# Audio tower: convolutions, importance pooling, attention and routed experts

A Trainium2 kernel in raw Bass, and a series of changes to it. Each change is traced through the code, then its result is given.

The kernel runs five phases: `conv_phase`, `importance_phase`, `pool_phase`, `attention_phase` and `ffn_phase`. In each phase the engines run their lists of stages through `pipeline`, which peels the first and last trips and loops over the rest with an unroll of two. Many working buffers in SBUF have two slots picked by `lo % 2`, and matmul results go to the eight banks of `ps`. Semaphores order the engines: `filled[stage]` counts finished matmul groups, a counter per stage counts the copies out of PSUM, and waits such as `i - 1` at `lo >= 2` guard the reuse of a slot. In attention, keys and values are shared by the 16 heads, and the scale `rq` of each query head is applied inside the exponential.

## The inputs

The reference program's inputs, by name, type and shape:

~~~text
x: float32 [64, 1, 10240]
L0_tok_conv0_w: float32 [128, 1, 10]
L0_tok_conv0_b: float32 [128]
L0_tok_conv1_w: float32 [128, 128, 8]
L0_tok_conv1_b: float32 [128]
L0_tok_conv2_w: float32 [128, 128, 4]
L0_tok_conv2_b: float32 [128]
L0_tok_conv3_w: float32 [128, 128, 4]
L0_tok_conv3_b: float32 [128]
L0_tok_n0_w: float32 [128]
L0_tok_n0_b: float32 [128]
L0_tok_n1_w: float32 [128]
L0_tok_n1_b: float32 [128]
L0_tok_n2_w: float32 [128]
L0_tok_n2_b: float32 [128]
L0_tok_n3_w: float32 [128]
L0_tok_n3_b: float32 [128]
L0_tok_n4_w: float32 [128]
L0_tok_n4_b: float32 [128]
L0_tok_mlp_w1: float32 [128, 512]
L0_tok_mlp_b1: float32 [512]
L0_tok_mlp_w2: float32 [512, 512]
L0_tok_mlp_b2: float32 [512]
L0_tok_mlp_w3: float32 [512, 1]
L0_tok_mlp_b3: float32 [1]
L0_attn_wq: float32 [1024, 64]
L0_attn_wkv: float32 [128, 64]
L0_attn_wo: float32 [64, 1024]
L0_attn_q_norm_w: float32 [64]
L0_attn_k_norm_w: float32 [64]
L0_ffn_gamma: float32 [64]
L0_ffn_beta: float32 [64]
L0_ffn_Wr: float32 [64, 8]
L0_ffn_br: float32 [8]
L0_ffn_W1: float32 [8, 64, 128]
L0_ffn_b1: float32 [8, 128]
L0_ffn_W2: float32 [8, 128, 64]
L0_ffn_b2: float32 [8, 64]
~~~

## The kernel

This version passes the check below. Parts that the changes do not touch are left out, as marked.

~~~python
from contextlib import ExitStack
import numpy as np
import concourse.bass as bass
from concourse import mybir
F32 = mybir.dt.float32
BF16 = mybir.dt.bfloat16
U32 = mybir.dt.uint32
ALU = mybir.AluOpType
ACT = mybir.ActivationFunctionType
AX_X = mybir.AxisListType.X
B = 64
L = 10240
C = 128
K0, ST0, PAD0 = 10, 5, 3
T0, T1, T2, T3 = 2048, 512, 256, 128
TN = T3 // 2
DMLP = 512
NH, DH = 16, 64
E, HID = 8, 128
EPS = 1e-5
EPS_RMS = 1.1920929e-07
PAIRS = B // 2
QUADS = B // 4
KR = K0 + 1
NG = 8
GR = NG * KR
GC = T0 // NG
PH0 = T1 + 1
CONSTS = [("ident", 128), ("cmat", 128), ("ones127", 128), ("gmask", 128), ("blkones", 128), ("tri", 128),
          ("stri", 128), ("ones", 128), ("mask", 128), ("iota", 64), ("cap", 64), ("ropec", 64), ("ropes", 64),
          ("iota8", 8)]
PARAMS = ["b1", "b2", "b3", "g0", "g1", "g2", "g3", "g4", "e0", "e1", "e2", "e3", "e4"]
# ... lines 33 to 38 left out
def pipeline(eng, count, stages, unroll=2):
    deepest = max(lag for _, lag in stages)
    first = deepest + 1 + (-(deepest + 1)) % unroll
    end = count - (count - first) % unroll
    def peeled(n):
        for f, lag in stages:
            if 0 <= n - lag < count:
                f(n - lag, n - lag)
    for n in range(first):
        peeled(n)
    with eng.Fori(first // unroll, end // unroll) as r:
        for u in range(unroll):
            for f, lag in stages:
                f(r * unroll + (u - lag), first + u - lag)
    for n in range(end, count + deepest):
        peeled(n)
# ... lines 55 to 68 left out
ORDER_CONV = [("conv1a", 2, "ya"), ("hT", 5, "aux"), ("conv0a0", 1, "y0a"), ("conv0a1", 1, "y0b"),
# ... lines 70 to 72 left out
ORDER_MLP = [("m10", 0, "z0"), ("m20", 1, "w0"), ("m11", 0, "z1"), ("m21", 1, "w1"), ("m12", 0, "z0"),
             ("m22", 1, "w2"), ("m13", 0, "z1"), ("m23", 1, "w3"), ("m3", 2, "imp")]
ORDER_POOL = [("pool", 0, "p"), ("poolT", 1, "t")]
ORDER_ATT = [("q0", 1, "m0"), ("sc0", 2, "sa"), ("q1", 1, "m1"), ("pt0", 3, "p0"), ("pt1", 3, "p1"),
# ... lines 77 to 79 left out
ORDER_ROUTE = [("xt", 1, "a"), ("lg", 2, "b")]
ORDER_EXP = [("w10", 0, "h0"), ("w27", 1, "y")] + [
    s for e in range(1, E) for s in ((f"w1{e}", 0, f"h{e % 2}"), (f"w2{e - 1}", 0, "y"))]
def stand_alone(ve, V):
    ve.tensor_copy(V["carrier"][:, 1:2], V["carrier"][:, 0:1])
def audio_tower(nc, A, out):
    const_at, n_const = offsets(CONSTS)
    with ExitStack() as ctx:
        def sb(name, shape, dt=F32):
            return ctx.enter_context(nc.sbuf_tensor(name, shape, dt))
        def sem(name):
            return ctx.enter_context(nc.semaphore(name))
        ps = ctx.enter_context(nc.psum_tensor("ps", [128, 8, 512], F32))
        const = sb("const", [128, n_const])
        K = {name: const[:, a:a + n] for name, (a, n) in const_at.items()}
        par = sb("par", [128, len(PARAMS)])
        P_ = {name: par[:, n:n + 1] for n, name in enumerate(PARAMS)}
# ... lines 97 to 129 left out
        with nc.Block() as block:
# ... lines 131 to 142 left out
            def _(ve):
# ... lines 144 to 153 left out
                ve.tensor_copy(identb[:], K["ident"]).then_inc(su_v, 1)
                ve.tensor_copy(maskb[:], K["mask"].unsqueeze(1).to_broadcast([128, 4, 128])).then_inc(su_v, 1)
                ve.wait_ge(ld_conv, 16)
                ve.tensor_reduce(wmean[:], w123[:], AX_X, ALU.add).then_inc(su_v, 1)
                ve.wait_ge(su_v, 8)
                ve.tensor_scalar(wmean[:], wmean[:], 1.0 / C, None, ALU.mult).then_inc(su_v, 1)
                ve.wait_ge(su_v, 9)
                ve.tensor_tensor(w123[:], w123[:], wmean[:].unsqueeze(2).to_broadcast([128, 16, C]),
# ... lines 162 to 166 left out
                ve.wait_ge(su_p, 3)
                ve.tensor_tensor(gram[:], ps[0:GR, 2, 0:GR], K["gmask"][0:GR, 0:GR], ALU.mult).then_inc(su_v, 1)
                ve.wait_ge(ld_late, 13 * 16)
                ve.scalar_tensor_tensor(out=wqk[:], in0=qkw[:, 0:DH], scalar=float(DH) ** -0.5,
                                        in1=qkw[:, DH:2 * DH], op0=ALU.mult, op1=ALU.mult).then_inc(su_v, 1)
                ve.wait_ge(su_v, 14)
            @block.tensor
            def _(pe):
                pe.wait_ge(ld_const, 48)
                pe.wait_ge(su_v, 5)
                pe.transpose(ps[:, 0, 0:GR], w0[:, NG, :], K["ident"][0:GR, 0:GR]).then_inc(su_p, 1)
                pe.matmul(ps[:, 1, 0:3], K["cmat"], par[:, 0:3], start=True, stop=True).then_inc(su_p, 1)
                pe.wait_ge(su_v, 11)
                pe.matmul(ps[0:GR, 2, 0:GR], w0t[:], w0t[:], start=True, stop=True).then_inc(su_p, 1)
        V = dict(carrier=carrier, ps=ps, K=K, P=P_, w0=w0, w123=w123, gram=gram, bcen=bcen, epsc=epsc, mw1=mw1, mw2=mw2, mcol=mcol,
                 cs=cs, mv=mv, rstd=rstd, wqkv=wqkv, wo=wo, wqk=wqk, identb=identb, maskb=maskb, fcol=fcol, fwr=fwr,
                 fbr=fbr, fw1=fw1, fb1=fb1, fw2=fw2, fb2=fb2)
        with ExitStack() as tok:
            V["hT"] = tok.enter_context(nc.sbuf_tensor("hT", [128, B * C], F32))
            with ExitStack() as mlp:
                V["h3"] = mlp.enter_context(nc.sbuf_tensor("h3", [128, B * T3], F32))
                early = tok.enter_context(ExitStack())
                numbers = []
                def early_sem(name):
                    handle = early.enter_context(nc.semaphore(name))
# ... lines 192 to 195 left out
            V["h4"] = tok.enter_context(nc.sbuf_tensor("h4", [128, B, TN], F32))
# ... lines 197 to 204 left out
def conv_phase(nc, A, V, sem):
# ... lines 206 to 208 left out
    with ExitStack() as ctx:
        def sb(name, shape, dt=F32):
            return ctx.enter_context(nc.sbuf_tensor(name, shape, dt))
# ... lines 212 to 220 left out
        NORMS = ("1a", "1b", "2", "3")
        WIDTH = {"1a": T1, "1b": T1, "2": 2 * T2, "3": 2 * T3}
        BIAS = {"1a": 0, "1b": 0, "2": 1, "3": 2}
# ... lines 224 to 247 left out
        YB = {"1a": ps[:, 4, :], "1b": ps[:, 5, :], "2": ps[:, 4, :], "3": ps[:, 7, 0:2 * T3]}
        with nc.Block() as block:
            @block.sync
            def _(sp):
                def load(i, lo):
                    if lo >= 2:
                        sp.wait_ge(s_xs, i - 1)
                    sp.dma_start(x8[:, lo % 2, :], A["x8"][bass.ds(i * GR, GR), :]).then_inc(ld_x[lo % 2], 16)
                pipeline(sp, PAIRS, [(load, 0)])
            @block.tensor
            def _(pe):
                def bank_free(stage, i, lo):
                    p = prev(stage, i, lo)
                    if p:
                        pe.wait_ge(read[p[0]], p[1] + 1)
# ... lines 263 to 274 left out
                    def f(i, lo):
                        bank_free(stage, i, lo)
                        pe.wait_ge(s_xs, i + 1)
                        for q in (2 * half, 2 * half + 1):
                            for g in range(2):
                                last = pe.matmul(ps[:, q, g * GC:(g + 1) * GC], w0[:, 2 * q + g, :],
                                                 xs[:, lo % 2, row * GC:(row + 1) * GC], start=True, stop=True)
                        last.then_inc(filled[stage], 1)
# ... lines 283 to 307 left out
                    def f(i, lo):
                        bank_free("var" + s, i, lo)
                        pe.wait_ge(s_sq[s], i + 1)
                        pe.matmul(ps[:, 6, 0:WIDTH[s]], K["ones127"], sq[s][:], start=True,
                                  stop=True).then_inc(filled["var" + s], 1)
# ... lines 313 to 330 left out
                    def f(i, lo):
                        ac.wait_ge(filled[stage], i + 1)
                        if lo >= 2:
                            ac.wait_ge(filled["conv1" + "ab"[row]], i - 1)
                        o = h0[:, lo % 2, row, 2 * half * PH0:2 * (half + 1) * PH0].rearrange(
                            "p (q t) -> p q t", q=2)[:, :, 1 - half:1 - half + T1]
                        ac.activation(o, ps[:, 2 * half:2 * half + 2, :], ACT.Relu, bias=P_["e0"],
                                      scale=P_["g0"]).then_inc(s_h0[stage], 1)
                    return f
                def square(s, stage):
                    def f(i, lo):
                        ac.wait_ge(filled[stage], i + 1)
                        if lo >= 1:
                            ac.wait_ge(filled["var" + s], i)
                        ac.activation(sq[s][:], YB[s], ACT.Square, bias=bcen[:, BIAS[s]:BIAS[s] + 1]
                                      ).then_inc(s_sq[s], 1)
                    return f
                def rsqrt(s):
                    def f(i, lo):
                        ac.wait_ge(filled["var" + s], i + 1)
                        ac.activation(lnv[s][:], ps[:, 6, 0:WIDTH[s]], ACT.Ln, bias=epsc[:, 0:1]
                                      ).then_inc(s_ln[s], 1)
                        if lo >= 1:
                            ac.wait_ge(s_yn[s], i)
                        ac.wait_ge(s_ln[s], i + 1)
                        ac.activation(rs[s][:], lnv[s][:], ACT.Exp, scale=-0.5).then_inc(s_rs[s], 1)
# ... lines 357 to 399 left out
            def _(ve):
                def keep_t(i, lo):
                    ve.wait_ge(filled["hT"], i + 1)
                    ve.tensor_copy(hT[:, bass.ds(i * (2 * C), 2 * C)], ps[:, 7, 0:2 * C]).then_inc(s_hT, 1)
                def keep(i, lo):
                    ve.wait_ge(s_act["3"], i + 1)
                    ve.tensor_copy(h3[:, bass.ds(i * (2 * T3), 2 * T3)],
                                   h3s[:, lo % 2, :, :].rearrange("p r t -> p (r t)")).then_inc(s_keep, 1)
                def product(i, lo):
                    ve.wait_ge(filled["statu"], i + 1)
                    if lo >= 1:
                        ve.wait_ge(filled["statv"], i)
                    ve.tensor_tensor(gx[:], ps[0:GR, 7, :], x8[:, lo % 2, :], ALU.mult).then_inc(s_gx, 1)
                def scaled(i, lo):
                    ve.wait_ge(s_r0, i + 1)
                    if lo >= 2:
                        ve.wait_ge(filled["conv0b1"], i - 1)
                    ve.tensor_tensor(xs[:, lo % 2, :], x8[:, lo % 2, :], r0[:], ALU.mult).then_inc(s_xs, 1)
                def norm(s):
                    def f(i, lo):
                        ve.wait_ge(s_rs[s], i + 1)
                        if lo >= 1:
                            ve.wait_ge(s_act[s], i)
                        ve.scalar_tensor_tensor(out=yn[s][:], in0=YB[s], scalar=bcen[:, BIAS[s]:BIAS[s] + 1],
                                                in1=rs[s][:], op0=ALU.add, op1=ALU.mult).then_inc(s_yn[s], 1)
                    return f
                pipeline(ve, PAIRS, [(keep_t, 5), (keep, 5), (product, 0), (norm("1a"), 2), (scaled, 0),
                                     (norm("1b"), 2), (norm("2"), 3), (norm("3"), 4)])
            @block.gpsimd
            def _(po):
                def pad0(row):
                    def f(i, lo):
                        po.wait_ge(s_h0["conv0" + "ab"[row] + "0"], i + 1)
                        po.wait_ge(s_h0["conv0" + "ab"[row] + "1"], i + 1)
                        h = h0[:, lo % 2, row, :]
                        for to, frm in ((0, 1), (PH0, 3 * PH0), (3 * PH0 - 1, PH0 - 1), (4 * PH0 - 1, 4 * PH0 - 2)):
                            e = h[:, frm:frm + 1]
                            last = po.tensor_tensor(h[:, to:to + 1], e, K["ones"][:, 0:1], ALU.mult)
                        last.then_inc(s_pad0[row], 1)
                    return f
                def pad1(i, lo):
                    po.wait_ge(s_act["1a"], i + 1)
                    po.wait_ge(s_act["1b"], i + 1)
                    one = K["ones"][:, 0:2].unsqueeze(2)
                    front, back = h1[:, lo % 2, :, 1:2], h1[:, lo % 2, :, T1:T1 + 1]
                    po.tensor_tensor(h1[:, lo % 2, :, 0:1], front, one, ALU.mult)
                    po.tensor_tensor(h1[:, lo % 2, :, T1 + 1:T1 + 2], back, one, ALU.mult).then_inc(s_pad1, 1)
                def pad2(i, lo):
                    po.wait_ge(s_act["2"], i + 1)
                    one = K["ones"][:, 0:2].unsqueeze(2)
                    front, back = h2[:, lo % 2, :, 1:2], h2[:, lo % 2, :, T2:T2 + 1]
                    po.tensor_tensor(h2[:, lo % 2, :, 0:1], front, one, ALU.mult)
                    po.tensor_tensor(h2[:, lo % 2, :, T2 + 1:T2 + 2], back, one, ALU.mult).then_inc(s_pad2, 1)
                pipeline(po, PAIRS, [(pad0(0), 1), (pad0(1), 1), (pad1, 2), (pad2, 3)])
def importance_phase(nc, V, sem):
    ps, K, h3, cs = V["ps"], V["K"], V["h3"], V["cs"]
    mw1, mw2, mcol = V["mw1"], V["mw2"], V["mcol"]
    NT = 4 * T3
    prev = previous(ORDER_MLP, QUADS)
    with ExitStack() as ctx:
        def sb(name, shape, dt=F32):
            return ctx.enter_context(nc.sbuf_tensor(name, shape, dt))
# ... lines 462 to 471 left out
        with nc.Block() as block:
            @block.tensor
            def _(pe):
                def layer1(m):
                    def f(i, lo):
                        p = prev(f"m1{m}", i, lo)
                        if p:
                            pe.wait_ge(read[p[0]], p[1] + 1)
                        pe.matmul(ps[:, m % 2, :], mw1[:, m * 128:(m + 1) * 128], h3[:, bass.ds(i * NT, NT)],
                                  start=True, stop=True).then_inc(filled[f"m1{m}"], 1)
# ... lines 482 to 504 left out
                pe.wait_ge(s_imp, 1)
                pe.matmul(ps[:, 0, 0:B], K["ones"], imp[:], start=True, stop=True).then_inc(s_tot, 1)
                pe.wait_ge(s_imp, 3)
                pe.matmul(ps[:, 1, 0:B], K["stri"], impn[:], start=True, stop=True)
# ... lines 509 to 512 left out
                    def f(i, lo):
                        ac.wait_ge(filled[f"m1{m}"], i + 1)
                        if lo >= 2:
                            ac.wait_ge(filled["m23"], i - 1)
                        ac.activation(z1[:, lo % 2, m, :], ps[:, m % 2, :], ACT.Gelu,
                                      bias=mcol[:, m:m + 1]).then_inc(s_z1[m], 1)
                    return f
                def gelu2(m):
                    def f(i, lo):
                        ac.wait_ge(filled[f"m2{m}"], i + 1)
                        if lo >= 2:
                            ac.wait_ge(filled["m3"], i - 1)
                        ac.activation(z2[:, lo % 2, m, :], ps[:, 2 + m, :], ACT.Gelu,
                                      bias=mcol[:, 4 + m:5 + m]).then_inc(s_z2[m], 1)
# ... lines 527 to 532 left out
            def _(ve):
# ... lines 534 to 538 left out
                ve.scalar_tensor_tensor(out=impn[:], in0=imp[:], scalar=float(TN), in1=rtot[:], op0=ALU.mult,
                                        op1=ALU.mult).then_inc(s_imp, 1)
                ve.wait_ge(s_tot, 2)
                ve.tensor_copy(cs[:], ps[:, 1, 0:2 * B].rearrange("p (k b) -> p k b", k=2)).then_inc(s_cum, 1)
                ve.wait_ge(s_cum, 1)
def pool_phase(nc, V, sem):
# ... lines 545 to 547 left out
    with ExitStack() as ctx:
        def sb(name, shape, dt=F32):
            return ctx.enter_context(nc.sbuf_tensor(name, shape, dt))
        part = sb("part", [128, 4, TN])
        wm = sb("wm", [128, 2, 384])
        st = sb("pst", [128, 6])
        pm = sb("pm", [128, 2, 2])
        lr = sb("plr", [128, 1])
        pr = sb("pr", [128, 2])
        xh = sb("xh", [128, 2, C])
        st4 = sb("pst4", [128, 2, 6])
        mvs = sb("pmvs", [128, 2, 2])
        lrs = sb("plrs", [128, B])
        filled = {s: sem("pf_" + s) for s, _, _ in ORDER_POOL}
        s_zero, s_part, s_wm, s_st, s_pm, s_lr, s_pr = (sem("p_" + n) for n in
                                                         ("zero", "part", "wm", "st", "pm", "lr", "pr"))
        s_xh, s_h4, s_st4, s_mv, s_all = (sem("p_" + n) for n in ("xh", "h4", "st4", "mv", "all"))
        read = {"pool": s_xh, "poolT": s_h4}
        with nc.Block() as block:
            @block.tensor
            def _(pe):
# ... lines 569 to 577 left out
                def pool_t(i, lo):
# ... lines 579 to 581 left out
                    pe.wait_ge(s_xh, i + 1)
                    pe.transpose(ps[:, 1, 0:128], xh[:, lo % 2, :], K["ident"]).then_inc(filled["poolT"], 1)
                pipeline(pe, PAIRS, [(pool, 0), (pool_t, 1)])
            @block.vector
            def _(ve):
# ... lines 587 to 602 left out
                def stats(i, lo):
                    ve.wait_ge(filled["pool"], i + 1)
                    if lo >= 1:
                        ve.wait_ge(s_pm, i)
                    ve.bn_stats(st[:], ps[:, 0, 0:C]).then_inc(s_st, 1)
                    if lo >= 2:
                        ve.wait_ge(s_xh, i - 1)
                    ve.wait_ge(s_st, i + 1)
                    stand_alone(ve, V)
                    ve.bn_aggr(pm[:, lo % 2, :], st[:]).then_inc(s_pm, 1)
                def whiten(i, lo):
                    ve.wait_ge(s_pr, i + 1)
                    if lo >= 2:
                        ve.wait_ge(filled["poolT"], i - 1)
                    ve.tensor_scalar(xh[:, lo % 2, :], ps[:, 0, 0:C], pm[:, lo % 2, 0:1], pr[:, lo % 2:lo % 2 + 1],
                                     ALU.subtract, ALU.mult).then_inc(s_xh, 1)
                def stats4(i, lo):
                    ve.wait_ge(s_h4, i + 1)
                    if lo >= 1:
                        ve.wait_ge(s_mv, 2 * i)
                    stand_alone(ve, V)
                    for r in range(2):
                        last = ve.bn_stats(st4[:, r, :], h4[:, bass.ds(2 * i + r, 1), :].rearrange("p a n -> p (a n)"))
                    last.then_inc(s_st4, 1)
                    ve.wait_ge(s_st4, i + 1)
                    stand_alone(ve, V)
                    for r in range(2):
                        last = ve.bn_aggr(mvs[:, r, :], st4[:, r, :])
                    last.then_inc(s_mv, 1)
                    ve.wait_ge(s_mv, 2 * i + 1)
                    ve.tensor_copy(mv[:, bass.ds(2 * i, 2), :], mvs[:]).then_inc(s_mv, 1)
                ve.memset(wm[:], 0.0).then_inc(s_zero, 1)
                ve.wait_ge(s_zero, 1)
                pipeline(ve, PAIRS, [(weights, 0), (stats, 0), (whiten, 0), (stats4, 2)])
                ve.wait_ge(s_all, 1)
            @block.scalar
            def _(ac):
# ... lines 640 to 652 left out
                pipeline(ac, PAIRS, [(rsqrt, 0), (relu, 1)])
                ac.wait_ge(s_mv, 2 * PAIRS)
                ac.activation(lrs[:], mv[:, :, 1], ACT.Ln, bias=epsc[:, 0:1]).then_inc(s_all, 1)
                ac.wait_ge(s_all, 1)
                ac.activation(rstd[:], lrs[:], ACT.Exp, scale=-0.5).then_inc(s_all, 1)
                ac.wait_ge(s_all, 2)
def attention_phase(nc, V, sem):
# ... lines 660 to 662 left out
    T, QK = C, NH * DH
    prev = previous(ORDER_ATT, B)
    HH = NH // 2
    with ExitStack() as ctx:
        def sb(name, shape, dt=F32):
            return ctx.enter_context(nc.sbuf_tensor(name, shape, dt))
# ... lines 669 to 689 left out
        st = sb("ast", [T, 6])
        mvs = sb("amvs", [T, 2])
        lrs = sb("alrs", [T, B])
        filled = {s: sem("af_" + s) for s, _, _ in ORDER_ATT}
        names = ("xn", "xT", "tq0", "tq1", "tk", "v", "qr0", "qr1", "qrk", "sqa", "sqb", "ssq", "lrq", "rq", "qT0",
                 "qT1", "kn", "kT", "vs", "mx0", "mx1", "nb0", "nb1", "ex0", "ex1", "rc0", "rc1", "pn0", "pn1",
                 "pT0", "pT1", "pT2", "pT3", "oT0", "oT1", "res", "st", "mv", "all", "zero")
        S = {n: sem("a_" + n) for n in names}
        read = {"q0": S["tq0"], "q1": S["tq1"], "kv": S["v"], "sc0": S["ex0"], "sc1": S["ex1"], "qt0": S["qT0"],
                "qt1": S["qT1"], "kt": S["kT"], "pt0": S["pT0"], "pt1": S["pT1"], "pt2": S["pT2"], "pt3": S["pT3"],
                "pv0": S["oT0"], "pv1": S["oT1"], "wo": S["res"], "xt": S["xT"]}
        M0, M1 = 6, 7
        sc = [ps[:, 2 * h:2 * h + 2, :].rearrange("p a b -> p (a b)").rearrange("p (h s) -> p h s", h=HH)
              for h in range(2)]
        with nc.Block() as block:
            @block.tensor
            def _(pe):
                def bank_free(stage, i, lo):
                    p = prev(stage, i, lo)
                    if p:
                        pe.wait_ge(read[p[0]], p[1] + 1)
                def x_t(i, lo):
                    bank_free("xt", i, lo)
                    pe.wait_ge(S["xn"], i + 1)
                    pe.transpose(ps[:, M1, 0:T], xn[:, lo % 2, :], K["ident"]).then_inc(filled["xt"], 1)
                def project(stage, bank, at, n):
                    def f(i, lo):
                        bank_free(stage, i, lo)
                        pe.wait_ge(S["xT"], i + 1)
                        pe.matmul(ps[:, bank, 0:n], xT[:, lo % 2, :], wqkv[:, at:at + n], start=True,
                                  stop=True).then_inc(filled[stage], 1)
                    return f
                def q_t(h, bank):
                    def f(i, lo):
                        bank_free(f"qt{h}", i, lo)
                        pe.wait_ge(S[f"qr{h}"], i + 1)
                        for p in range(4):
                            at = (4 * h + p) * 2 * DH
                            last = pe.transpose(ps[:, bank, p * T:(p + 1) * T], qr[:, at:at + 2 * DH], K["ident"])
                        last.then_inc(filled[f"qt{h}"], 1)
# ... lines 730 to 735 left out
                def scores(h):
                    def f(i, lo):
                        bank_free(f"sc{h}", i, lo)
                        if h == 0:
                            pe.wait_ge(S["kT"], i + 1)
                        pe.wait_ge(S[f"qT{h}"], i + 1)
                        for j in range(2):
                            pe.matmul(ps[:, 2 * h + j, :], identb[:], maskb[:].rearrange("p a s -> p (a s)"),
                                      start=True, stop=False, skip_group_check=True)
                        for n in range(4):
                            for j in range(2):
                                o = 64 * j
                                last = pe.matmul(ps[:, 2 * h + j, n * T:(n + 1) * T],
                                                 qT[o:o + 64, lo % 2, 4 * h + n, :], kT[o:o + 64, lo % 2, :],
                                                 start=False, stop=(n == 3), skip_group_check=True)
                        last.then_inc(filled[f"sc{h}"], 1)
                    return f
                def p_t(j):
                    def f(i, lo):
                        bank_free(f"pt{j}", i, lo)
# ... lines 756 to 762 left out
                def p_v(h):
                    def f(i, lo):
                        bank_free(f"pv{h}", i, lo)
                        if h == 0:
                            pe.wait_ge(S["vs"], i + 1)
                        pe.wait_ge(S[f"pT{2 * h}"], i + 1)
                        pe.wait_ge(S[f"pT{2 * h + 1}"], i + 1)
# ... lines 770 to 774 left out
                def w_o(i, lo):
                    bank_free("wo", i, lo)
                    pe.wait_ge(S["oT0"], i + 1)
                    pe.wait_ge(S["oT1"], i + 1)
                    for p in range(HH):
                        last = pe.matmul(ps[:, M0, 0:DH], oT[:, p, :], wo[:, p, :], start=(p == 0),
# ... lines 781 to 788 left out
            def _(ve):
                def layer_norm(i, lo):
                    if lo >= 2:
                        ve.wait_ge(filled["xt"], i - 1)
                    ve.tensor_scalar(xn[:, lo % 2, 0:DH], h4[:, bass.ds(i, 1), :].rearrange("p a n -> p (a n)"),
                                     mv[:, bass.ds(i, 1), 0:1].rearrange("p a n -> p (a n)"),
                                     rstd[:, bass.ds(i, 1)], ALU.subtract, ALU.mult).then_inc(S["xn"], 1)
                def x_copy(i, lo):
                    ve.wait_ge(filled["xt"], i + 1)
                    if lo >= 2:
                        ve.wait_ge(filled["kv"], i - 1)
                    ve.tensor_copy(xT[:, lo % 2, :], ps[0:DH, M1, 0:T]).then_inc(S["xT"], 1)
                def rope(stage, bank, n, at, products, added):
                    def f(i, lo):
                        ve.wait_ge(filled[stage], i + 1)
                        if lo >= 1:
                            ve.wait_ge(S[added], i)
                        x = ps[:, bank, 0:n * DH].rearrange("p (h d) -> p h d", h=n)
                        a = t1[:, at:at + n * DH].rearrange("p (h d) -> p h d", h=n)
                        b = t2[:, at:at + n * DH].rearrange("p (h d) -> p h d", h=n)
                        half = DH // 2
                        cos = K["ropec"].unsqueeze(1).to_broadcast([T, n, DH])
                        sin = K["ropes"].unsqueeze(1).to_broadcast([T, n, DH])
                        ve.tensor_tensor(a, x, cos, ALU.mult)
                        ve.tensor_tensor(b[:, :, 0:half], x[:, :, half:DH], sin[:, :, 0:half], ALU.mult)
                        ve.tensor_tensor(b[:, :, half:DH], x[:, :, 0:half], sin[:, :, half:DH], ALU.mult
                                         ).then_inc(S[products], 1)
                    return f
                def v_copy(i, lo):
                    if lo >= 2:
                        ve.wait_ge(S["vs"], i - 1)
                    ve.tensor_copy(vt[:, lo % 2, :], ps[:, M0, DH:2 * DH]).then_inc(S["v"], 1)
                def sums(i, lo):
                    ve.wait_ge(S["sqa"], i + 1)
# ... lines 823 to 827 left out
                def k_norm(i, lo):
                    ve.wait_ge(S["rq"], i + 1)
                    if lo >= 1:
                        ve.wait_ge(filled["kt"], i)
                    ve.scalar_tensor_tensor(out=kn[:], in0=qr[:, QK:QK + DH].unsqueeze(1).to_broadcast([T, 2, DH]),
                                            scalar=rq[:, lo % 2, NH:NH + 1],
                                            in1=wqk[:].unsqueeze(1).to_broadcast([T, 2, DH]), op0=ALU.mult,
                                            op1=ALU.mult).then_inc(S["kn"], 1)
                def k_copy(i, lo):
                    ve.wait_ge(filled["kt"], i + 1)
                    if lo >= 2:
                        ve.wait_ge(filled["sc1"], i - 1)
                    ve.tensor_copy(kT[:, lo % 2, :], ps[:, M0, 0:T]).then_inc(S["kT"], 1)
                def maximum(h):
                    def f(i, lo):
                        ve.wait_ge(filled[f"sc{h}"], i + 1)
                        if lo >= 1:
                            ve.wait_ge(S[f"nb{h}"], i)
                        ve.tensor_reduce(mx[:, h, :], sc[h], AX_X, ALU.max).then_inc(S[f"mx{h}"], 1)
                        ve.wait_ge(S[f"mx{h}"], i + 1)
                        if lo >= 1:
                            ve.wait_ge(S[f"ex{h}"], i)
                        ve.scalar_tensor_tensor(out=nb[:, h, :].rearrange("p (j n) -> p j n", j=2),
                                                in0=mx[:, h, :].rearrange("p (j n) -> p j n", j=2), scalar=-1.0,
                                                in1=rq[:, lo % 2, h * HH:(h + 1) * HH].rearrange(
                                                    "p (n j) -> p j n", j=2), op0=ALU.mult,
                                                op1=ALU.mult).then_inc(S[f"nb{h}"], 1)
                    return f
                def recip(h):
                    def f(i, lo):
                        ve.wait_ge(S[f"ex{h}"], i + 1)
                        if lo >= 2:
                            ve.wait_ge(S[f"pn{h}"], i - 1)
                        ve.reciprocal(rc[:, lo % 2, h * HH:(h + 1) * HH], sm[:, lo % 2, h * HH:(h + 1) * HH]
                                      ).then_inc(S[f"rc{h}"], 1)
                    return f
                def p_copy(j):
                    def f(i, lo):
                        ve.wait_ge(filled[f"pt{j}"], i + 1)
                        if lo >= 1:
                            ve.wait_ge(filled[f"pv{j // 2}"], i)
                        ve.tensor_copy(pT[:, 4 * j:4 * j + 4, :],
                                       ps[:, 4 + j % 2, :].rearrange("p (h t) -> p h t", h=4)).then_inc(S[f"pT{j}"], 1)
                    return f
                def residual(i, lo):
                    ve.wait_ge(filled["wo"], i + 1)
                    h = h4[:, bass.ds(i, 1), :].rearrange("p a n -> p (a n)")
                    ve.tensor_tensor(h, ps[:, M0, 0:DH], h, ALU.add).then_inc(S["res"], 1)
                    ve.wait_ge(S["res"], i + 1)
                    stand_alone(ve, V)
                    ve.bn_stats(st[:], h).then_inc(S["st"], 1)
                    ve.wait_ge(S["st"], 2 * i + 1)
                    if lo >= 1:
                        ve.wait_ge(S["mv"], i)
                    stand_alone(ve, V)
                    ve.bn_aggr(mvs[:], st[:]).then_inc(S["st"], 1)
                    ve.wait_ge(S["st"], 2 * i + 2)
                    ve.tensor_copy(mv[:, bass.ds(i, 1), :].rearrange("p a n -> p (a n)"), mvs[:]).then_inc(S["mv"], 1)
                ve.memset(xn[:], 0.0).then_inc(S["zero"], 1)
                ve.wait_ge(S["zero"], 1)
                pipeline(ve, B, [(recip(1), 3), (rope("q0", M0, 8, 0, "tq0", "qr0"), 1), (maximum(0), 2),
                                 (rope("q1", M1, 8, 512, "tq1", "qr1"), 1), (p_copy(0), 3), (p_copy(1), 3),
                                 (rope("kv", M0, 1, QK, "tk", "qrk"), 1), (v_copy, 1), (maximum(1), 2),
                                 (layer_norm, 0), (sums, 1), (p_copy(2), 3), (p_copy(3), 3), (k_norm, 1),
                                 (recip(0), 2), (k_copy, 1), (residual, 3), (x_copy, 0)])
                ve.wait_ge(S["all"], 1)
            @block.scalar
            def _(ac):
# ... lines 896 to 905 left out
                def rms(i, lo):
# ... lines 907 to 909 left out
                    if lo >= 2:
                        ac.wait_ge(S["nb1"], i - 1)
                    ac.activation(rq[:, lo % 2, :], lrq[:], ACT.Exp, scale=-0.5).then_inc(S["rq"], 1)
                def exps(h):
                    def f(i, lo):
                        ac.wait_ge(S[f"nb{h}"], i + 1)
                        if lo >= 2:
                            ac.wait_ge(filled[f"pt{2 * h + 1}"], i - 1)
                            ac.wait_ge(S[f"rc{h}"], i - 1)
                        for n in range(HH):
                            head = h * HH + 2 * (n % 4) + n // 4
                            last = ac.activation(pb[:, lo % 2, head, :], sc[h][:, n, :], ACT.Exp,
                                                 bias=nb[:, h, n:n + 1], scale=rq[:, lo % 2, head:head + 1],
                                                 accum_out=sm[:, lo % 2, head:head + 1])
                        last.then_inc(S[f"ex{h}"], 1)
                    return f
                def q_copy(h, bank):
                    def f(i, lo):
                        ac.wait_ge(filled[f"qt{h}"], i + 1)
                        if lo >= 2:
                            ac.wait_ge(filled[f"sc{h}"], i - 1)
                        ac.activation(qT[:, lo % 2, 4 * h:4 * h + 4, :],
                                      ps[:, bank, :].rearrange("p (h t) -> p h t", h=4), ACT.Copy
                                      ).then_inc(S[f"qT{h}"], 1)
                    return f
                def o_copy(h):
                    def f(i, lo):
                        ac.wait_ge(filled[f"pv{h}"], i + 1)
                        if lo >= 1:
                            ac.wait_ge(filled["wo"], i)
                        ac.activation(oT[:, 4 * h:4 * h + 4, :], ps[:, M1, :].rearrange("p (h t) -> p h t", h=4),
                                      ACT.Copy).then_inc(S[f"oT{h}"], 1)
                    return f
                pipeline(ac, B, [(square0, 1), (exps(0), 2), (square1, 1), (o_copy(0), 3), (rms, 1), (q_copy(0, M0), 1),
                                 (q_copy(1, M1), 1), (o_copy(1), 3), (exps(1), 2)])
                ac.wait_ge(S["mv"], B)
                ac.activation(lrs[:], mv[:, :, 1], ACT.Ln, bias=epsc[:, 0:1]).then_inc(S["all"], 1)
                ac.wait_ge(S["all"], 1)
                ac.activation(rstd[:], lrs[:], ACT.Exp, scale=-0.5).then_inc(S["all"], 1)
                ac.wait_ge(S["all"], 2)
            @block.gpsimd
            def _(po):
                def rotate(part, at, n, products):
                    def f(i, lo):
                        po.wait_ge(S[products], i + 1)
                        if lo >= 1:
                            if part == "k":
                                po.wait_ge(S["kn"], i)
                            else:
                                po.wait_ge(filled[f"qt{part}"], i)
                            po.wait_ge(S["sqa" if part == "0" else "sqb"], i)
                        po.tensor_tensor(qr[:, at:at + n], t1[:, at:at + n], t2[:, at:at + n], ALU.add
                                         ).then_inc(S["qr" + part], 1)
                    return f
                def normalize(h):
                    def f(i, lo):
                        po.wait_ge(S[f"rc{h}"], i + 1)
                        p = pb[:, lo % 2, h * HH:(h + 1) * HH, :]
                        po.tensor_tensor(p, p, rc[:, lo % 2, h * HH:(h + 1) * HH].unsqueeze(2).to_broadcast([T, HH, T]),
                                         ALU.mult).then_inc(S[f"pn{h}"], 1)
                    return f
                def v_pass(i, lo):
                    po.wait_ge(S["v"], i + 1)
                    if lo >= 2:
                        po.wait_ge(filled["pv1"], i - 1)
                    po.tensor_tensor(vs[:, lo % 2, :], vt[:, lo % 2, :], K["ones"][:, 0:DH], ALU.mult
                                     ).then_inc(S["vs"], 1)
                pipeline(po, B, [(rotate("0", 0, 512, "tq0"), 1), (normalize(1), 3), (rotate("1", 512, 512, "tq1"), 1),
                                 (rotate("k", QK, DH, "tk"), 1), (v_pass, 2), (normalize(0), 2)])
def ffn_phase(nc, V, out, sem):
    ps, K, epsc = V["ps"], V["K"], V["epsc"]
    h4, mv, rstd = V["h4"], V["mv"], V["rstd"]
    fcol, fwr, fbr, fw1, fb1, fw2, fb2 = (V[n] for n in ("fcol", "fwr", "fbr", "fw1", "fb1", "fw2", "fb2"))
    T, NT = C, 4 * C
    with ExitStack() as ctx:
        def sb(name, shape, dt=F32):
            return ctx.enter_context(nc.sbuf_tensor(name, shape, dt))
# ... lines 987 to 1006 left out
        S = {n: sem("r_" + n) for n in names}
        prev = previous(ORDER_ROUTE, QUADS)
        read = {"xt": S["xt"], "lg": S["lg"]}
        with nc.Block() as block:
            @block.tensor
            def _(pe):
                def x_t(i, lo):
                    p = prev("xt", i, lo)
                    if p:
                        pe.wait_ge(read[p[0]], p[1] + 1)
                    pe.wait_ge(S["x2"], i + 1)
                    for r in range(4):
                        last = pe.transpose(ps[:, 0, r * T:(r + 1) * T], xs2[:, lo % 2, r, :], K["ident"])
                    last.then_inc(filled["xt"], 1)
                def route(i, lo):
                    p = prev("lg", i, lo)
                    if p:
                        pe.wait_ge(read[p[0]], p[1] + 1)
                    pe.wait_ge(S["xt"], i + 1)
                    for r in range(4):
                        last = pe.matmul(ps[:, 1, r * E:(r + 1) * E], xt[:, lo % 2, r * T:(r + 1) * T], fwr[:],
# ... lines 1028 to 1031 left out
            def _(ac):
# ... lines 1033 to 1040 left out
                def affine(i, lo):
                    ac.wait_ge(filled["xt"], i + 1)
                    if lo >= 2:
                        ac.wait_ge(filled["lg"], i - 1)
                        ac.wait_ge(S["xa"], i - 1)
                    ac.activation(xt[:, lo % 2, :], ps[0:DH, 0, :], ACT.Identity, bias=fcol[:, 1:2],
                                  scale=fcol[:, 0:1]).then_inc(S["xt"], 1)
                def expd(i, lo):
                    ac.wait_ge(S["df"], i + 1)
# ... lines 1050 to 1054 left out
            def _(po):
                def keep(i, lo):
                    po.wait_ge(S["xt"], i + 1)
                    po.tensor_copy(xa[:, bass.ds(i * NT, NT)], xt[:, lo % 2, :]).then_inc(S["xa"], 1)
                pipeline(po, QUADS, [(keep, 1)])
            @block.vector
            def _(ve):
                def first_norm(i, lo):
# ... lines 1063 to 1073 left out
                    for r in range(4):
                        last = ve.bn_stats(st[:, r, :], xs1[:, lo % 2, r, :])
                    last.then_inc(S["st"], 1)
                    ve.wait_ge(S["st"], i + 1)
                    if lo >= 2:
                        ve.wait_ge(S["r3"], i - 1)
# ... lines 1080 to 1083 left out
                def second_norm(i, lo):
                    ve.wait_ge(S["r3"], i + 1)
                    if lo >= 2:
                        ve.wait_ge(filled["xt"], i - 1)
                    for r in range(4):
                        last = ve.tensor_scalar(xs2[:, lo % 2, r, 0:DH], xs1[:, lo % 2, r, :], m3[:, lo % 2, r, 0:1],
                                                r3[:, lo % 2, r:r + 1], ALU.subtract, ALU.mult)
                    last.then_inc(S["x2"], 1)
                def best_two(i, lo):
# ... lines 1093 to 1095 left out
                    ve.tensor_tensor(lg[:], ps[:, 1, 0:4 * E].rearrange("p (r e) -> p r e", r=4),
                                     fbr[:].unsqueeze(1).to_broadcast([T, 4, E]), ALU.add).then_inc(S["lg"], 1)
                    ve.wait_ge(S["lg"], i + 1)
                    stand_alone(ve, V)
# ... lines 1100 to 1111 left out
                def spread(i, lo):
# ... lines 1113 to 1119 left out
                    ve.wait_ge(S["w"], 3 * i + 2)
                    ve.tensor_tensor(w12[:, 1, :], w12[:, 0, :], ex[:], ALU.mult).then_inc(S["w"], 1)
                    ve.wait_ge(S["w"], 3 * i + 3)
                    for k in range(2):
# ... lines 1124 to 1126 left out
                    ve.wait_ge(S["wf"], 2 * i + 1)
                    ve.tensor_tensor(hot[:], hot[:], w12[:].unsqueeze(3).to_broadcast([T, 2, 4, E]), ALU.mult
                                     ).then_inc(S["done"], 1)
                    ve.wait_ge(S["done"], i + 1)
                    ve.tensor_tensor(wf[:, bass.ds(4 * i, 4), :], hot[:, 0, :, :], hot[:, 1, :, :], ALU.add
                                     ).then_inc(S["wf"], 1)
                ve.memset(xs2[:], 0.0).then_inc(S["zero"], 1)
                ve.wait_ge(S["zero"], 1)
                pipeline(ve, QUADS, [(first_norm, 0), (second_norm, 0), (best_two, 2), (spread, 2)])
                ve.wait_ge(S["wf"], 2 * QUADS)
        hh = sb("fhh", [HID, 2, 2 * T])
        yb = sb("fyb", [T, 2, 2, E * DH])
        yw = sb("fyw", [T, 2, 2, E * DH])
        ys = sb("fys", [T, 2, DH])
        yo = sb("fyo", [T, 2, 2, DH])
        filled = {s: sem("ef_" + s) for s, _, _ in ORDER_EXP}
        X = {n: sem("e_" + n) for n in ("yb", "yw", "ys", "yo")}
# ... lines 1144 to 1146 left out
        with nc.Block() as block:
# ... lines 1148 to 1150 left out
                    def f(i, lo):
                        pe.matmul(ps[:, e % 2, 0:2 * T], fw1[:, e, :], xa[:, bass.ds(i * 2 * T, 2 * T)], start=True,
                                  stop=True).then_inc(filled[f"w1{e}"], 1)
# ... lines 1154 to 1182 left out
            def _(ve):
                def bias(i, lo):
# ... lines 1185 to 1187 left out
                    ve.tensor_tensor(yb[:, lo % 2, :, :], ps[:, 2 + 2 * (lo % 2):4 + 2 * (lo % 2), :],
                                     fb2[:].unsqueeze(1).to_broadcast([T, 2, E * DH]), ALU.add).then_inc(X["yb"], 1)
                def combine(i, lo):
                    ve.wait_ge(X["yw"], i + 1)
# ... lines 1192 to 1215 left out
            def _(sp):
                def store(i, lo):
                    sp.wait_ge(X["yo"], i + 1)
                    sp.dma_start(out_v[:, bass.ds(2 * i, 2), :], yo[:, lo % 2, :, :]).then_inc(stored[lo % 2], 16)
                pipeline(sp, PAIRS, [(store, 0)])
                for s in stored:
# ... lines 1222 to 1244 left out
def kernel(**inputs):
# ... lines 1246 to 1286 left out
    A = {}
    for name in list(arrays):
        v = np.ascontiguousarray(arrays.pop(name))
        arrays[f"in_{name}"] = v
        A[name] = nc.dram_tensor(f"in_{name}", v.shape, F32, kind="ExternalInput").ap()
    out = nc.dram_tensor("out", (B, C, TN), F32, kind="ExternalOutput").ap()
# ... lines 1293 to 1296 left out
~~~

## The check

Each version is built for the chip and then run in the instruction-level simulator with its race detector on. The run must end, and the outputs must be finite and agree with the reference within bounds. A version can fail by a data race (a PSUM bank conflict among them), a semaphore race, a deadlock, NaN or inf, wrong values, a read of memory that it has not written, or a refusal by the build. The simulator fills memory that was never written with NaN and refuses most reads of bytes that still belong to an earlier tile.

## Change 1, to the kernel above

~~~diff
--- before.py
+++ after.py
@@ -1130,8 +1130,6 @@
                     ve.wait_ge(S["done"], i + 1)
                     ve.tensor_tensor(wf[:, bass.ds(4 * i, 4), :], hot[:, 0, :, :], hot[:, 1, :, :], ALU.add
                                      ).then_inc(S["wf"], 1)
-                ve.memset(xs2[:], 0.0).then_inc(S["zero"], 1)
-                ve.wait_ge(S["zero"], 1)
                 pipeline(ve, QUADS, [(first_norm, 0), (second_norm, 0), (best_two, 2), (spread, 2)])
                 ve.wait_ge(S["wf"], 2 * QUADS)
         hh = sb("fhh", [HID, 2, 2 * T])
~~~

The change drops the `memset` of `xs2` to zero, with its wait on `S["zero"]`, that ran before the routing pipeline on the vector engine. Two things are to be checked: whether every column of `xs2` that the transposes in `x_t` read has been written by then, and whether the rows `ps[0:DH, 0, :]` that `affine` reads depend only on columns that `second_norm` writes.

`second_norm` writes `xs2[:, lo % 2, r, 0:DH]`, columns 0 to 63 for each `r`, and its increment of `S["x2"]` releases `pe.wait_ge(S["x2"], i + 1)` in `x_t`. The transpose reads `xs2[:, lo % 2, r, :]` and fills all 128 partitions of `ps[:, 0, r * T:(r + 1) * T]`, so it reads 128 columns. Columns 64 to 127 had their zeros from the dropped `memset`. They are now read as found. The simulator does not refuse this transpose's read of those columns, so what counts is where those columns go.

The Trainium skill, in "TensorE: Matmul & The Clock Gate", gives a transpose as `out = in.T @ identity`. Output partition m is built from column m alone, so a NaN in columns 64 to 127 stays on partitions 64 to 127. `affine` reads `ps[0:DH, 0, :]`, partitions 0 to 63, which come only from the columns that `second_norm` wrote. `xt`, and through it `keep` and `route`, receives the same values as with zeros. The dropped wait held the vector engine only behind its own `memset`.

Verdict: it passes the check.

Result: the version passed the check.

## Change 2, on top of change 1

~~~diff
--- before.py
+++ after.py
@@ -883,8 +883,6 @@
                     ve.bn_aggr(mvs[:], st[:]).then_inc(S["st"], 1)
                     ve.wait_ge(S["st"], 2 * i + 2)
                     ve.tensor_copy(mv[:, bass.ds(i, 1), :].rearrange("p a n -> p (a n)"), mvs[:]).then_inc(S["mv"], 1)
-                ve.memset(xn[:], 0.0).then_inc(S["zero"], 1)
-                ve.wait_ge(S["zero"], 1)
                 pipeline(ve, B, [(recip(1), 3), (rope("q0", M0, 8, 0, "tq0", "qr0"), 1), (maximum(0), 2),
                                  (rope("q1", M1, 8, 512, "tq1", "qr1"), 1), (p_copy(0), 3), (p_copy(1), 3),
                                  (rope("kv", M0, 1, QK, "tk", "qrk"), 1), (v_copy, 1), (maximum(1), 2),
@@ -917,7 +915,7 @@
                             ac.wait_ge(filled[f"pt{2 * h + 1}"], i - 1)
                             ac.wait_ge(S[f"rc{h}"], i - 1)
                         for n in range(HH):
-                            head = h * HH + 2 * (n % 4) + n // 4
+                            head = h * HH + n
                             last = ac.activation(pb[:, lo % 2, head, :], sc[h][:, n, :], ACT.Exp,
                                                  bias=nb[:, h, n:n + 1], scale=rq[:, lo % 2, head:head + 1],
                                                  accum_out=sm[:, lo % 2, head:head + 1])
@@ -1130,6 +1128,8 @@
                     ve.wait_ge(S["done"], i + 1)
                     ve.tensor_tensor(wf[:, bass.ds(4 * i, 4), :], hot[:, 0, :, :], hot[:, 1, :, :], ALU.add
                                      ).then_inc(S["wf"], 1)
+                ve.memset(xs2[:], 0.0).then_inc(S["zero"], 1)
+                ve.wait_ge(S["zero"], 1)
                 pipeline(ve, QUADS, [(first_norm, 0), (second_norm, 0), (best_two, 2), (spread, 2)])
                 ve.wait_ge(S["wf"], 2 * QUADS)
         hh = sb("fhh", [HID, 2, 2 * T])
~~~

The change removes the zeroing of `xn` in `attention_phase`, restores the zeroing of `xs2` in `ffn_phase`, and makes `exps` compute `head` as `h * HH + n`. Two things are to be checked: whether every column of `xn` that `x_t` transposes has been written, and whether `head` in `exps` names the head whose scores `scores` put at `sc[h][:, n, :]`.

`layer_norm` writes `xn[:, lo % 2, 0:DH]`, 64 columns, while `x_t` transposes `xn[:, lo % 2, :]` into 128 partitions of `ps[:, M1, 0:T]`. A transpose takes column c to partition c, and `x_copy` reads `ps[0:DH, M1, 0:T]`. Whatever lies in columns 64 to 127 ends on partitions that are not copied, so this place does no harm.

`q_t` transposes `qr` from `at = (4 * h + p) * 2 * DH`, 128 columns that hold heads 8h+2p and 8h+2p+1. `q_copy` stores them as chunk 4h+p of `qT`, the even head on partitions 0 to 63 and the odd one on 64 to 127. `scores` uses `o = 64 * j` and chunk `4 * h + n` for bank `2 * h + j`, so slot 4j+n of `sc[h]` holds head 8h+2n+j. For `h` = 0 the slots hold heads 0, 2, 4, 6, 1, 3, 5, 7.

`exps` now labels them 0 to 7, which is right only in slots 0 and 7. Slot 1 carries head 2, but is scaled by `rq` of head 1 and stored at `pb` index 1. Six of eight heads get a wrong scale and a wrong place, so the attention output is wrong.

Verdict: it gives wrong values.

Result: the version gave wrong values.

~~~text
output 0 (64, 128, 64): relative error 5.316e-01 (under 2e-2 is asked for); farthest at (9, 109, 26): 2.8210885524749756 for -13.368925094604492
~~~

## Change 3, to the kernel above

~~~diff
--- before.py
+++ after.py
@@ -847,10 +847,8 @@
                         ve.wait_ge(S[f"mx{h}"], i + 1)
                         if lo >= 1:
                             ve.wait_ge(S[f"ex{h}"], i)
-                        ve.scalar_tensor_tensor(out=nb[:, h, :].rearrange("p (j n) -> p j n", j=2),
-                                                in0=mx[:, h, :].rearrange("p (j n) -> p j n", j=2), scalar=-1.0,
-                                                in1=rq[:, lo % 2, h * HH:(h + 1) * HH].rearrange(
-                                                    "p (n j) -> p j n", j=2), op0=ALU.mult,
+                        ve.scalar_tensor_tensor(out=nb[:, h, :], in0=mx[:, h, :], scalar=-1.0,
+                                                in1=rq[:, lo % 2, h * HH:(h + 1) * HH], op0=ALU.mult,
                                                 op1=ALU.mult).then_inc(S[f"nb{h}"], 1)
                     return f
                 def recip(h):
@@ -917,7 +915,7 @@
                             ac.wait_ge(filled[f"pt{2 * h + 1}"], i - 1)
                             ac.wait_ge(S[f"rc{h}"], i - 1)
                         for n in range(HH):
-                            head = h * HH + 2 * (n % 4) + n // 4
+                            head = h * HH + n
                             last = ac.activation(pb[:, lo % 2, head, :], sc[h][:, n, :], ACT.Exp,
                                                  bias=nb[:, h, n:n + 1], scale=rq[:, lo % 2, head:head + 1],
                                                  accum_out=sm[:, lo % 2, head:head + 1])
~~~

The change makes `maximum` pair `mx` with `rq` in plain order when it forms `nb`, and makes `exps` compute `head` as `h * HH + n`. Two things are to be checked: whether slot `n` of `sc[h]`, as `scores` fills it, holds head `h * HH + n`, and whether each `nb[:, h, n:n + 1]` is built from the same `rq` column that `exps` uses as its scale.

In `q_t` the line `at = (4 * h + p) * 2 * DH` picks two neighbouring heads, 8h+2p and 8h+2p+1, and the transpose puts them on partitions 0 to 63 and 64 to 127 of chunk 4h+p in `qT`. `scores` then writes `ps[:, 2 * h + j, n * T:(n + 1) * T]` from `qT[o:o + 64, lo % 2, 4 * h + n, :]` with `o = 64 * j`. Bank `2 * h` gets the four even heads and bank `2 * h + 1` the four odd ones. Since `sc[h]` joins the two banks, its slots 0 to 7 for `h` = 1 hold heads 8, 10, 12, 14, 9, 11, 13, 15. The new `head` names them 8 to 15 in order, which fits slots 0 and 7 only.

`maximum` now forms `nb` slot n from `mx` slot n and `rq` column h * HH + n, and `exps` scales by that same column. Bias and scale agree, so the second place holds.

The agreement is on the wrong head. Slot 1 for `h` = 1 holds raw scores of head 10, is multiplied by `rq` of head 9, and lands at `pb` index 9. `normalize` divides by the sum kept at that same index, so the rows add to one but belong to another head, with another head's scale. The output is wrong.

Verdict: it gives wrong values.

Result: the version gave wrong values.

~~~text
output 0 (64, 128, 64): relative error 5.316e-01 (under 2e-2 is asked for); farthest at (9, 109, 26): 2.8210928440093994 for -13.368925094604492
~~~

## Change 4, to the kernel above

~~~diff
--- before.py
+++ after.py
@@ -742,11 +742,11 @@
                         for j in range(2):
                             pe.matmul(ps[:, 2 * h + j, :], identb[:], maskb[:].rearrange("p a s -> p (a s)"),
                                       start=True, stop=False, skip_group_check=True)
-                        for n in range(4):
-                            for j in range(2):
-                                o = 64 * j
+                            for n in range(4):
+                                head = 8 * h + 4 * j + n
+                                o = 64 * (head % 2)
                                 last = pe.matmul(ps[:, 2 * h + j, n * T:(n + 1) * T],
-                                                 qT[o:o + 64, lo % 2, 4 * h + n, :], kT[o:o + 64, lo % 2, :],
+                                                 qT[o:o + 64, lo % 2, head // 2, :], kT[o:o + 64, lo % 2, :],
                                                  start=False, stop=(n == 3), skip_group_check=True)
                         last.then_inc(filled[f"sc{h}"], 1)
                     return f
@@ -847,10 +847,8 @@
                         ve.wait_ge(S[f"mx{h}"], i + 1)
                         if lo >= 1:
                             ve.wait_ge(S[f"ex{h}"], i)
-                        ve.scalar_tensor_tensor(out=nb[:, h, :].rearrange("p (j n) -> p j n", j=2),
-                                                in0=mx[:, h, :].rearrange("p (j n) -> p j n", j=2), scalar=-1.0,
-                                                in1=rq[:, lo % 2, h * HH:(h + 1) * HH].rearrange(
-                                                    "p (n j) -> p j n", j=2), op0=ALU.mult,
+                        ve.scalar_tensor_tensor(out=nb[:, h, :], in0=mx[:, h, :], scalar=-1.0,
+                                                in1=rq[:, lo % 2, h * HH:(h + 1) * HH], op0=ALU.mult,
                                                 op1=ALU.mult).then_inc(S[f"nb{h}"], 1)
                     return f
                 def recip(h):
@@ -917,7 +915,7 @@
                             ac.wait_ge(filled[f"pt{2 * h + 1}"], i - 1)
                             ac.wait_ge(S[f"rc{h}"], i - 1)
                         for n in range(HH):
-                            head = h * HH + 2 * (n % 4) + n // 4
+                            head = h * HH + n
                             last = ac.activation(pb[:, lo % 2, head, :], sc[h][:, n, :], ACT.Exp,
                                                  bias=nb[:, h, n:n + 1], scale=rq[:, lo % 2, head:head + 1],
                                                  accum_out=sm[:, lo % 2, head:head + 1])
~~~

The change reorders the matmuls in `scores` so that each bank takes four consecutive heads, and makes `maximum` and `exps` index heads in plain order. Two things are to be checked: whether `scores`, `maximum` and `exps` agree on the head in each slot of `sc[h]`, and whether successive matmuls from partitions 0 and 64 of `qT` and `kT` never write one PSUM bank at the same time.

`scores` now sets `head = 8 * h + 4 * j + n`, reads chunk `head // 2` of `qT` at partition `o = 64 * (head % 2)`, and writes columns `n * T` of bank `2 * h + j`. `q_t` puts the even head of each chunk on partitions 0 to 63 and the odd one on 64 to 127, so slot 4j+n of `sc[h]` holds head 8h+4j+n. `maximum` pairs that slot with the same `rq` column, and `exps` uses `h * HH + n`. All three agree.

For `h` = 0 and `j` = 0, `n` = 0 gives `o` = 0 and writes `ps[:, 0, 0:128]`; `n` = 1 gives `o` = 64 and writes `ps[:, 0, 128:256]`. Both write all 128 partitions of bank 0, and the only update is `last.then_inc(filled[f"sc{h}"], 1)`, after all eight, so no wait parts them.

The Trainium skill, in "TensorE: Matmul & The Clock Gate", says that matmuls in distinct row groups run concurrently; in order of start and end they still overlap. Its page "PSUM — Partial Sum Buffer" says that row tiles may not write one bank and quadrant together, and that the guard goes by bank and quadrant, not by address. The two writes race, on a chip too.

Verdict: it fails with a data race.

Result: the version failed with a data race.

~~~text
PsumBankConflict: PSUM bank conflict (core 0): PE WRITE(ps) and the earlier PE WRITE(ps) both use PSUM bank 0, partitions 0-31, and nothing orders them: the earlier instruction is PE instruction #2231 and engine PE is only synchronized with PE instructions through #2228. PSUM collision: two Tensor Engine matmuls from different row tiles (stationary operands at SBUF partitions 0 and 64, tiling mode 64x128) write the same PSUM bank quadrant (partitions 0-127 and 0-127) without ordering. The PE array runs different row tiles of one tiling mode concurrently; on trn2 this is NRT error 1004 (PSUM_COLLISION) at 4 or more fp32 columns per matmul and silently wrong sums at 1-2 columns. Order the two with a semaphore wait, or put them on different banks. (neuron-cc's scheduler fences such pairs, in a pass concourse does not run; Tile serializes the accesses to each PSUM bank.)
[cut]
~~~
